# A change to a kernel

A Trainium2 kernel in Tile. Each change is traced through the code before it is run; then its result is given, and at the end why.

## The inputs

From the reference program:

~~~python
kernel_name = 'mk_adaln_d1_jaxref_r4_555c22'
~~~

The reference program's inputs, by name, type and shape:

~~~text
L0_attn_x: float32 [4, 512, 512]
L0_attn_Wq: float32 [512, 2048]
L0_attn_bq: float32 [2048]
L0_attn_Wk: float32 [512, 2048]
L0_attn_bk: float32 [2048]
L0_attn_Wv: float32 [512, 2048]
L0_attn_bv: float32 [2048]
L0_attn_Wo: float32 [2048, 512]
L0_attn_bo: float32 [512]
L0_ffn_gate_weight: float32 [8, 512]
L0_ffn_w_gate: float32 [8, 352, 512]
L0_ffn_w_up: float32 [8, 352, 512]
L0_ffn_w_down: float32 [8, 512, 352]
L0_ffn_sw_gate: float32 [704, 512]
L0_ffn_sw_up: float32 [704, 512]
L0_ffn_sw_down: float32 [512, 704]
L0_c: float32 [4, 512]
L0_wmod: float32 [512, 3072]
~~~

## The kernel

This version passes the check below. Parts that the changes do not touch are left out, as marked.

~~~python
from contextlib import ExitStack
import concourse.bass as bass
import concourse.tile as tile
from concourse import mybir
from concourse._compat import with_exitstack
from concourse.masks import make_causal_mask, make_identity
F32 = mybir.dt.float32
AF = mybir.ActivationFunctionType
ALU = mybir.AluOpType
AX = mybir.AxisListType
PSUM = bass.MemoryType.PSUM
P = 128
B, S, D = 4, 512, 512
H, DH = 16, 128
NE, F, NSH = 8, 352, 2
NC = D // P
NTB = S // P
GH = 4
NG = H // GH
# ... lines 20 to 27 left out
TOPK = 2
# ... lines 29 to 35 left out
SA, CA, GA, SB, CB, GB = range(6)
# ... lines 37 to 55 left out
):
# ... lines 57 to 59 left out
    const = ctx.enter_context(tc.tile_pool(name="const", bufs=1))
    psum = ctx.enter_context(tc.tile_pool(name="psum", bufs=2, space=PSUM))
    small = ctx.enter_context(tc.tile_pool(name="small", bufs=4))
    work = ctx.enter_context(tc.tile_pool(name="work", bufs=2))
    banks = ExitStack()
    attention = True
    psum2 = banks.enter_context(tc.tile_pool(name="psum2", bufs=1, space=PSUM))
    def bank(tag, name):
        if tag in ("ps", "pt"):
            return psum.tile([P, 512], F32, tag=tag, name=name)
        bufs = {"w": 3, "po": 1}.get(tag) if attention else 2
        return psum2.tile([P, 512], F32, tag=tag, bufs=bufs, name=name)
# ... lines 72 to 77 left out
    before = const.tile([P, P], F32, name="before")
    nc.gpsimd.affine_select(
# ... lines 80 to 82 left out
        fill=0.0,
# ... lines 84 to 87 left out
    rank = const.tile([P, NE], F32, name="rank")
    slot0 = const.tile([P, NE], F32, name="slot0")
    full = const.tile([P, B * NTB], F32, name="full")
    ltri = const.tile([P, NE, NE], F32, name="ltri")
    tileno = const.tile([P, NT], F32, name="tileno")
    nc.gpsimd.memset(ltri, 0.0)
    for e in range(NE):
        nc.gpsimd.memset(rank[:, e : e + 1], float(NE - e))
# ... lines 96 to 103 left out
    dram = ctx.enter_context(tc.tile_pool(name="dram", bufs=1, space=bass.MemoryType.DRAM))
    xs = dram.tile([NROW, D], F32, name="xs")
    ys = dram.tile([NT * P, D], F32, name="ys")
    cT = const.tile([P, NC, B], F32, name="cT")
    nc.sync.dma_start(out=cT, in_=cond)
    bqT = const.tile([P, H], F32, name="bqT")
    bkT = const.tile([P, H], F32, name="bkT")
    bvT = const.tile([P, H], F32, name="bvT")
    gwT = const.tile([P, NC, NE], F32, name="gwT")
    mod = const.tile([P, 2, NC, B], F32, name="mod")
    hots = [const.tile([P, B * NTB, NE], F32, name=f"hots_{k}") for k in range(TOPK)]
    cw = [const.tile([P, B * NTB], F32, name=f"cw_{k}") for k in range(TOPK)]
    slots = [const.tile([P, B * NTB], I32, name=f"slots_{k}") for k in range(TOPK)]
# ... lines 117 to 133 stand in the diff
        )
        return wm
    def modulate(sec, wm):
        pm = bank("ps", f"pm_{sec}")[:B, :]
        for c in range(NC):
            nc.tensor.matmul(
                pm, lhsT=cs[:, c, :], rhs=wm[:, c, :], start=(c == 0), stop=(c == NC - 1)
            )
        row = work.tile([B, D], F32, tag="gy", name=f"row_{sec}")
        if sec in (CA, CB):
            nc.vector.tensor_scalar_add(row, pm, 1.0)
        elif sec in (SA, SB):
            nc.vector.tensor_copy(row, pm)
        else:
            sgn = work.tile([B, D], F32, tag="gy", name=f"sgn_{sec}")
            nc.vector.tensor_scalar(sgn, pm, 0.0, 2.0, op0=ALU.is_ge, op1=ALU.mult)
# ... lines 150 to 154 left out
        if sec in (SA, CA):
            pt = bank("pt", f"pmt_{sec}")
            for c in range(NC):
                nc.tensor.transpose(
                    pt[:, c * B : (c + 1) * B], row[:, c * P : (c + 1) * P], ident[:B, :B]
                )
            nc.vector.tensor_copy(
                mod[:, sec].rearrange("p c b -> p (c b)"), pt[:, : NC * B]
            )
        else:
            nc.sync.dma_start(out=mod_rows[sec], in_=row)
    def spread(dst, sec, b=None):
        if b is None:
            src = mod_rows[sec].unsqueeze(0).to_broadcast([P, B, D])
        else:
            src = mod_rows[sec, b : b + 1, :].to_broadcast([P, D])
        nc.sync.dma_start(out=dst, in_=src)
    right = ExitStack()
# ... lines 173 to 192 stand in the diff
                op1=ALU.mult,
            )
        return xh
    def turned_block(b, n, xh, c):
        pt = bank("pt", f"pln_{n}_{b}_{c}")
        for t in range(NTB):
            nc.tensor.transpose(
# ... lines 200 to 217 stand in the diff
            for k in range(2)
        ]
        spread(rows[0], CB, b)
        spread(rows[1], SB, b)
        for t in range(NTB):
            nc.vector.tensor_mul(xh[:, t, :], xh[:, t, :], rows[0])
            nc.gpsimd.tensor_add(xh[:, t, :], xh[:, t, :], rows[1])
    def bc(a):
        return a.unsqueeze(2).to_broadcast([P, NTB, NE])
    def route(b, xh):
        def t8(tag):
# ... lines 229 to 254 stand in the diff
        nc.vector.tensor_reduce(red, sc, AX.X, ALU.add)
        nc.vector.reciprocal(red, red)
        nc.vector.tensor_tensor(sc, sc, bc(red), ALU.mult)
        blks = slice(b * NTB, (b + 1) * NTB)
        def top(k):
            best, first = t1(f"m{k}"), t1(f"f{k}")
            hot = hots[k][:, blks, :]
            nc.vector.tensor_reduce(best, sc, AX.X, ALU.max)
            nc.vector.tensor_tensor(hot, sc, bc(best), ALU.is_equal)
            nc.vector.tensor_tensor(
                hot, hot, rank.unsqueeze(1).to_broadcast([P, NTB, NE]), ALU.mult
            )
            nc.vector.tensor_reduce(first, hot, AX.X, ALU.max)
            nc.vector.tensor_tensor(hot, hot, bc(first), ALU.is_equal)
            return best, hot
        m1, hot1 = top(0)
        nc.vector.scalar_tensor_tensor(
            sc, hot1, -2.0, sc, op0=ALU.mult, op1=ALU.add
        )
        m2, hot2 = top(1)
        den = t1("den")
        nc.vector.tensor_add(den, m1, m2)
        nc.vector.tensor_scalar_add(den, den, 1e-20)
        nc.vector.reciprocal(den, den)
        nc.vector.tensor_mul(cw[0][:, blks], m1, den)
        nc.vector.tensor_mul(cw[1][:, blks], m2, den)
        yield
        hit = t8("hit")
# ... lines 283 to 286 left out
        pr = bank("pt", f"prk_{b}")[:, : NTB * NE]
# ... lines 288 to 297 left out
        nc.vector.tensor_tensor(
            at[:, blks, :],
            pr.rearrange("p (t e) -> p t e", e=NE),
            slot0.unsqueeze(1).to_broadcast([P, NTB, NE]),
            ALU.add,
        )
        for k, hot in ((0, hot1), (1, hot2)):
            mine, slot = t8("mine"), t1("slot")
            nc.vector.tensor_mul(mine, hot, at[:, blks, :])
            nc.vector.tensor_reduce(slot, mine, AX.X, ALU.add)
# ... lines 308 to 320 left out
    def plan_tiles(shp):
# ... lines 322 to 329 left out
        count = t("count", NE)
# ... lines 331 to 335 left out
        tiles = t("tiles", NE)
        nc.vector.tensor_reduce(tiles, begun, AX.X, ALU.add)
        upto = t("upto", NE, NE)
        nc.vector.tensor_tensor(upto, ltri, over(tiles, NE), ALU.mult)
        ends = t("ends", NE)
        nc.vector.tensor_reduce(ends, upto, AX.X, ALU.add)
        past = t("past", NT, NE)
        nc.vector.tensor_tensor(past, each(tileno, NE), over(ends, NT), ALU.is_ge)
        which = t("which", NT)
        nc.vector.tensor_reduce(which, past, AX.X, ALU.add)
        nc.vector.tensor_scalar_min(which, which, float(NE - 1))
        expert_of = t("expert_of", NT, dt=I32)
        nc.vector.tensor_copy(expert_of, which)
        step = t("step", NE)
        nc.vector.tensor_scalar(
            step, tiles, float(-P), float(CAP), op0=ALU.mult, op1=ALU.add
        )
        nc.vector.tensor_tensor(past, past, over(step, NT), ALU.mult)
        nc.vector.tensor_reduce(which, past, AX.X, ALU.add)
        nc.vector.scalar_tensor_tensor(
            which, tileno, float(P), which, op0=ALU.mult, op1=ALU.add
# ... lines 357 to 359 left out
        move = t("move", NE)
        nc.vector.tensor_sub(move, ends, tiles)
        nc.vector.scalar_tensor_tensor(
            move, move, float(P), slot0, op0=ALU.mult, op1=ALU.subtract
# ... lines 364 to 366 left out
        for k in range(TOPK):
            mine, row, found = t("mine", B * NTB, NE), t("row", B * NTB), t(f"rows{k}", B * NTB, dt=I32)
            nc.vector.tensor_mul(mine, hots[k], at)
            nc.vector.tensor_reduce(row, mine, AX.X, ALU.add)
            nc.vector.tensor_copy(found, row)
            rows.append(found)
# ... lines 373 to 379 left out
    def sums_of_b(eng, w):
        eng.tensor_sub(w[:, 4], w[:, 3], w[:, 1])
        eng.tensor_sub(w[:, 1], w[:, 1], w[:, 0])
        eng.tensor_sub(w[:, 5], w[:, 3], w[:, 1])
        eng.tensor_sub(w[:, 6], w[:, 5], w[:, 2])
    att = left.enter_context(tc.tile_pool(name="att", bufs=2))
    wts = right.enter_context(tc.tile_pool(name="wts", bufs=2, side="right"))
    def seven(name, n, mm, take):
        def product(k):
            w = bank("w", f"w{k}_{name}")[:, :n]
            mm(k - 1, w)
# ... lines 391 to 407 stand in the diff
    def load_wq(j):
        w = wts.tile([P, 7, 2, DH], F32, tag="wq", name="wq")
        nc.sync.dma_start(out=w[:, :4].rearrange("p q c n -> p (q c n)"), in_=wq[j])
        sums_of_a(nc.gpsimd, w)
        return w
    def load_wk(i):
        w = wts.tile([P, 7, 2, DH], F32, tag="wk", name="wk")
        nc.sync.dma_start(out=w[:, :4].rearrange("p q c n -> p (q c n)"), in_=wk[i])
        sums_of_a(nc.gpsimd, w)
        return w
    def load_wv(g):
        w = wts.tile([P, 7, 2, 2 * DH], F32, tag="wv", bufs=1, name="wv")
# ... lines 420 to 422 left out
    def load_wo(b, g):
        w = att.tile([P, 2, 7, HW], F32, tag="wo", bufs=1, name=f"wo_{b}_{g}")
        nc.sync.dma_start(
            out=w[:, :, :4, :].rearrange("p h q n -> p h (q n)"),
            in_=wo[g].rearrange("p (h q) -> p h q", h=2),
        )
        nc.gpsimd.tensor_mul(
            w[:, :, :4, :].rearrange("p h (k s) n -> p h k (s n)", k=2),
            w[:, :, :4, :].rearrange("p h (k s) n -> p h k (s n)", k=2),
            ga_bc[b].unsqueeze(1).unsqueeze(1).to_broadcast([P, 2, 2, D]),
        )
        sums_of_b(nc.gpsimd, w.rearrange("p h q n -> p q h n"))
        return w
    def project_q(b, j, w, qT):
        def mm(i, dst):
            sa, sb_ = PROD[i]
            for c in range(2):
                nc.tensor.matmul(
                    dst,
                    lhsT=w[:, sa, c, :],
                    rhs=h7[b][:, sb_, c, :],
                    start=c == 0,
                    stop=c == 1,
                )
# ... lines 447 to 458 stand in the diff
            {
                "p1": lambda o, p: nc.scalar.activation(o, p, AF.Identity, bias=bias),
                "u2": lambda o, p, u: nc.vector.tensor_add(o, p, u),
# ... lines 462 to 476 stand in the diff
                for c in range(2):
                    nc.tensor.matmul(
                        dst[:, q * HW : (q + 1) * HW],
                        lhsT=ws2[q][:, sa, c, :],
                        rhs=h7[b][:, sb_, c, :],
                        start=q == 0 and c == 0,
                        stop=q == 1 and c == 1,
                    )
        def out(r, s):
            return kT[:, :, r, s * HW : (s + 1) * HW]
        def by_pair(a):
            return a.rearrange("p (q n) -> p q n", q=2)
        def biased(o, p, biases, scale=1.0):
            for q in range(2):
                nc.scalar.activation(
                    o[:, q], p[:, q], AF.Identity, bias=biases[q], scale=scale
                )
        def add(o, p, u, scale=qscale):
            nc.vector.scalar_tensor_tensor(
                o, by_pair(p), scale, by_pair(u), op0=ALU.mult, op1=ALU.add
            )
# ... lines 498 to 512 stand in the diff
            {
                "p1": lambda o, p: biased(by_pair(o), by_pair(p), bias, qscale),
                "u2": lambda o, p, u: add(by_pair(o), p, u),
                "u3": u3,
                "p5": lambda o, p: nc.scalar.mul(o, p, qscale),
                "22": lambda p5, u3: nc.gpsimd.tensor_add(
# ... lines 519 to 529 stand in the diff
        def mm(k, dst):
            sa, sb_ = PROD[k]
            for t2 in range(2):
                for c in range(2):
                    nc.tensor.matmul(
                        dst[:, t2 * HW : (t2 + 1) * HW],
                        lhsT=h7[b][:, sb_, c, t2 * P : (t2 + 1) * P],
                        rhs=w[:, sa, c, :],
# ... lines 538 to 550 stand in the diff
            {
                "p1": lambda o, p: nc.scalar.copy(o, p),
                "u2": lambda o, p, u: nc.vector.tensor_add(o, p, u),
                "u3": lambda o, p, u: nc.vector.tensor_add(o, p, u),
                "p5": lambda o, p: nc.scalar.copy(o, p),
                "22": lambda p5, u3: nc.gpsimd.tensor_add(
# ... lines 557 to 564 stand in the diff
        def mm(k, dst):
            sa, sb_ = PROD[k]
            for t2 in range(2):
                for hp in range(2):
                    nc.tensor.matmul(
                        dst[:, t2 * HW : (t2 + 1) * HW],
                        lhsT=oSs[hp][:, sa, t2 * P : (t2 + 1) * P],
                        rhs=w[:, hp, sb_, :],
                        start=t2 == 0 and hp == 0,
                        stop=t2 == 1 and hp == 1,
                    )
        def into(r, s):
            return xres[b][:, 2 * r : 2 * r + 2, s * HW : (s + 1) * HW]
# ... lines 578 to 584 stand in the diff
            nc.vector.tensor_sub(into(1, 0), into(1, 0), halves(p))
            add(nc.gpsimd, 1, 0, u3)
# ... lines 587 to 593 stand in the diff
            {
                "p1": lambda o, p: nc.scalar.copy(o, p),
                "u2": lambda o, p, u: nc.vector.tensor_add(o, p, u),
                "u3": lambda o, p, u: nc.vector.tensor_add(o, p, u),
                "p5": lambda o, p: nc.scalar.copy(o, p),
                "22": lambda p5, u3: add(nc.gpsimd, 1, 1, p5, u3),
                "21": less,
                "11": first,
                "12": last,
            },
# ... lines 604 to 611 stand in the diff
            ps = bank("ps", f"ps_{name}_{i}")
            q0 = h * S + i * P
            nc.tensor.matmul(
                ps[:, :n],
                lhsT=qT[:, q0 : q0 + P],
                rhs=kT[:, u // 2, u % 2, :n],
                start=True,
                stop=True,
            )
# ... lines 621 to 638 stand in the diff
            pt = bank("pt", f"ppt_{name}_{js[0]}")
            at = 0
            for j in js:
                for i in range(j, NTB):
                    nc.tensor.transpose(
                        pt[:, at : at + P],
                        prob[:, QO[i] + j * P : QO[i] + (j + 1) * P],
                        ident,
# ... lines 647 to 661 stand in the diff
            )
        nc.scalar.activation(
            oS[:, u % 2 : 4 : 2, :],
            po.rearrange("p (s n) -> p s n", s=2),
            AF.Identity,
            bias=bvT[:, h : h + 1],
# ... lines 668 to 676 stand in the diff
    wq_t = [load_wq(0), load_wq(1)]
    wv_t = [load_wv(0)]
# ... lines 679 to 690 stand in the diff
        gbo = work.tile([P, D], F32, tag="gy", name=f"gbo_{b}")
        nc.gpsimd.tensor_mul(gbo, bo_bc, ga_bc[b])
# ... lines 693 to 776 stand in the diff
                        with_bias(0)
                        wos[0] = load_wo(0, 0)
                    if mods:
# ... lines 780 to 793 stand in the diff
                        out=xs[k * n * P : (k + 1) * n * P, :].rearrange(
                            "(p n) (c w) -> p (n c) w", p=P, w=P
                        ),
                        in_=nothing.unsqueeze(1).to_broadcast([P, n * NC, P]),
                    )
            if G == NGB - 1:
                right.close()
# ... lines 801 to 808 stand in the diff
    attention = False
    psum2 = banks.enter_context(tc.tile_pool(name="psum3", bufs=2, space=PSUM))
    gb_bc = moe.tile([P, B, D], F32, tag="gb_bc", bufs=1, name="gb_bc")
    sgu = ws.rearrange("p (w c f) -> p w c f", w=2, c=NC)
    sdn = moe.tile([P, len(SCH), D], F32, tag="sdn", bufs=1, name="sdn")
    def shared_hidden(b, k):
        f0, fn = SCH[k]
        pg = bank("pj", f"pga_{b}_{k}")
        pu = bank("ps", f"pup_{b}_{k}")
        for w, ps in enumerate((pg, pu)):
            for c in range(NC):
                nc.tensor.matmul(
                    ps[:fn, :],
                    lhsT=sgu[:, w, c, f0 : f0 + fn],
                    rhs=h2s[b][:, c, :],
                    start=(c == 0),
                    stop=(c == NC - 1),
                )
        sg = moe.tile([P, S], F32, tag="sg", name=f"sg_{b}_{k}")
        nc.scalar.activation(sg[:fn, :], pg[:fn, :], AF.Silu)
        hid = moe.tile([P, S], F32, tag="hid", bufs=len(SCH) + 1, name=f"hid_{b}_{k}")
        nc.vector.tensor_mul(hid[:fn, :], sg[:fn, :], pu[:fn, :])
        return hid
    def shared_down(b, hids):
        for t in range(NTB):
            pd = bank("po", f"pd_{b}_{t}")
            for k, (_, fn) in enumerate(SCH):
# ... lines 836 to 843 left out
            sy = work.tile([P, D], F32, tag="gy", name=f"sy_{bt}")
            nc.vector.tensor_mul(sy, pd, gb_bc[:, b, :])
            nc.gpsimd.tensor_add(xres[b][:, t, :], xres[b][:, t, :], sy)
            if b >= half:
                finish(bt)
    wgu = [moe.tile([P, EGU], F32, tag=f"wgu{j}", bufs=1, name=f"wgu{j}") for j in range(2)]
    wdn = [moe.tile([P, EW - EGU], F32, tag=f"wdn{j}", bufs=1, name=f"wdn{j}") for j in range(2)]
# ... lines 851 to 857 left out
    def load_in(i):
        expert[i] = e = nc.sync.value_load(
            expert_of[0:1, i : i + 1], min_val=0, max_val=NE - 1
# ... lines 861 to 878 left out
    def tile_in(i, xt):
        pt = bank("pt", f"pxt_{i}")
# ... lines 881 to 890 left out
        for k, ps in enumerate((pg, pu)):
# ... lines 892 to 905 left out
    def tile_turn(i, ht):
        pt = bank("pt", f"pht_{i}")
# ... lines 908 to 913 left out
        nc.scalar.copy(hT_t[:96, 2, :], pt[:96, 2 * P : 3 * P])
        return hT_t
    def tile_down(i, hT_t):
        py = bank("po", f"pyt_{i}")
        for k, (_, fn) in enumerate(FCH):
            nc.tensor.matmul(
                py,
                lhsT=hT_t[:fn, k, :],
                rhs=wdn[i % 2][:fn, k * D : (k + 1) * D],
# ... lines 923 to 925 left out
        yt = moe.tile([P, D], F32, tag="yt", name=f"yt_{i}")
        nc.scalar.copy(yt, py)
# ... lines 928 to 930 left out
    half = B // 2
    def finish(bt):
        b, t = divmod(bt, NTB)
        nc.sync.dma_start(out=out[b, t * P : (t + 1) * P, :], in_=xres[b][:, t, :])
    y_sb = []
    def fetch(n, bt):
        if not y_sb:
            y_sb.append(work.tile([P, 2, TOPK, D], F32, tag="xh", bufs=1, name="y_sb"))
# ... lines 939 to 946 left out
    def combine(n, bt):
        b, t = divmod(bt, NTB)
        y1, y2 = (y_sb[0][:, n % 2, k, :] for k in range(TOPK))
        nc.vector.tensor_scalar_mul(y1, y1, cw[0][:, bt : bt + 1])
        nc.vector.scalar_tensor_tensor(
            y2, y2, cw[1][:, bt : bt + 1], y1, op0=ALU.mult, op1=ALU.add
        )
        nc.vector.tensor_mul(y2, y2, gb_bc[:, b, :])
        nc.gpsimd.tensor_add(xres[b][:, t, :], xres[b][:, t, :], y2)
        if b < half:
            finish(bt)
    with tc.manual_schedule(engines={ENG.PE, ENG.DVE, ENG.Activation, ENG.SP}):
        def load_h2(b):
            h2s[b] = moe.tile([P, NC, S], F32, tag="h2", bufs=2, name=f"h2s_{b}")
            nc.sync.dma_start(out=h2s[b].rearrange("p c s -> p (c s)"), in_=h2[b])
        load_h2(0)
        nc.sync.dma_start(
            out=sdn.rearrange("p k d -> p (k d)"), in_=wshr[:, 2 * NC * FS :]
# ... lines 965 to 971 stand in the diff
        first, rest = steps[: len(steps) // 2], steps[len(steps) // 2 :]
        hids = {b: [] for b in range(B)}
        def shared(b, k):
            hids[b].append(shared_hidden(b, k))
            if k == 0 and b % half > 0:
                shared_down(b - 1, hids.pop(b - 1))
        for n, step in enumerate(first):
            shared(*step)
            if n == 0:
                xh = normed(B - 1, 2)
                by_rows(B - 1, xh)
            elif n == 2:
# ... lines 984 to 995 stand in the diff
                load_down(1)
            elif n == 10:
                xts = {0: load_rows(0), 1: load_rows(1)}
        shared_down(half - 1, hids.pop(half - 1))
        turned = {0: tile_in(0, xts.pop(0))}
        flat, made = {}, {}
        for i in range(NT + 1):
            if i < NT:
                ht = tile_hidden(i, turned.pop(i))
# ... lines 1005 to 1007 left out
                if i + 1 < NT:
                    turned[i + 1] = tile_in(i + 1, xts.pop(i + 1))
            if i >= 1:
                yt = tile_down(i - 1, flat.pop(i - 1))
# ... lines 1012 to 1017 left out
        for n, step in enumerate(rest):
# ... lines 1019 to 1021 left out
            elif n <= len(order) // 2:
# ... lines 1023 to 1026 left out
            shared(*step)
        shared_down(B - 1, hids.pop(B - 1))
# ... lines 1029 to 1031 left out
def kernel(**inputs):
    import numpy as np
    import concourse.bacc as bacc
    from concourse.bass_utils import run_bass_kernel_spmd
    a = {k.removeprefix("L0_"): np.asarray(v) for k, v in inputs.items()}
    def per_head(v):
        return v.reshape(H, DH).T
# ... lines 1039 to 1044 left out
    def chunked(w):
        return w.T.reshape(NC, P, w.shape[0]).transpose(1, 0, 2)
# ... lines 1047 to 1091 left out
    for name, v in given.items():
        v = np.ascontiguousarray(v)
        arrays[f"in_{name}_dram"] = v
        args.append(
            nc.dram_tensor(
# ... lines 1097 to 1099 left out
    args.append(nc.dram_tensor("out_0_dram", (B, S, D), F32, kind="ExternalOutput").ap())
# ... lines 1101 to 1104 left out
~~~

## The check

Each version is built for the chip and then run in the instruction-level simulator with its race detector on. The run must end, and the outputs must be finite and agree with the reference within bounds. A version can fail by a data race, a semaphore race, a deadlock, NaN or inf, wrong values, a read of memory that it has not written, or a refusal by the build. The simulator fills memory that was never written with NaN and refuses most reads of bytes that still belong to an earlier tile. Tile gives a tile its slot at its first write; tiles of one tag take their slots in the order in which the code first writes them, while other ready work may be reordered; a deadlock over slots is found when the kernel is built.

## Change 1, to the kernel above

~~~diff
--- before.py
+++ after.py
@@ -117,17 +117,14 @@
     at = const.tile([P, B * NTB, NE], F32, name="at")
     seen = const.tile([P, B * NTB + 1, NE], F32, name="seen")
     nc.gpsimd.memset(seen[:, 0, :], 0.0)
-    xr = dram.tile([B // 2, P, NTB * D], F32, name="xr")
+    xr = dram.tile([B - 1, P, NTB * D], F32, name="xr")
     h2 = dram.tile([B, P, NC * S], F32, name="h2")
     xres = {}
-    def load_x(b):
-        xres[b] = work.tile([P, NTB, D], F32, tag="xres", name=f"xres_{b}")
-        nc.sync.dma_start(out=xres[b], in_=x[b].rearrange("(t p) d -> p t d", p=P))
     mod_rows = dram.tile([6, B, D], F32, name="mod_rows")
     cs = small.tile([P, NC, B], F32, tag="cs", bufs=1, name="cs")
     nc.scalar.activation(cs, cT, AF.Silu)
     def load_wmod(pool, tag, sec):
-        wm = pool.tile([P, NC, D], F32, tag=tag, bufs=3 if tag == "qT" else 1, name=f"wm_{sec}")
+        wm = pool.tile([P, NC, D], F32, tag=tag, bufs=2 if tag == "kT" else 1, name=f"wm_{sec}")
         nc.sync.dma_start(
             out=wm,
             in_=wmod[:, sec * D : (sec + 1) * D].rearrange("(c p) n -> p c n", p=P),
@@ -173,20 +170,24 @@
     left = ExitStack()
     h2s = {}
     def normed(b, n):
+        if n == 1:
+            src = xh = late["first"]
+        else:
+            src = xres[b]
+            xh = work.tile([P, NTB, D], F32, tag="xh", bufs=1, name=f"xh_{n}_{b}")
         mv = small.tile([P, NTB, 2], F32, tag="mv", name=f"mv_{n}_{b}")
         for t in range(NTB):
             st = small.tile([P, 6], F32, tag="st", name=f"st_{n}_{b}_{t}")
-            nc.vector.bn_stats(st, xres[b][:, t, :])
+            nc.vector.bn_stats(st, src[:, t, :])
             nc.vector.bn_aggr(mv[:, t, :], st)
         rstd = small.tile([P, NTB], F32, tag="rstd", name=f"rstd_{n}_{b}")
         nc.vector.tensor_scalar_add(rstd, mv[:, :, 1], EPS)
         nc.vector.reciprocal(rstd, rstd)
         nc.scalar.activation(rstd, rstd, AF.Sqrt)
-        xh = work.tile([P, NTB, D], F32, tag="xh", bufs=1, name=f"xh_{n}_{b}")
         for t in range(NTB):
             nc.vector.tensor_scalar(
                 xh[:, t, :],
-                xres[b][:, t, :],
+                src[:, t, :],
                 mv[:, t, 0:1],
                 rstd[:, t : t + 1],
                 op0=ALU.subtract,
@@ -200,18 +201,17 @@
                 pt[:, t * P : (t + 1) * P], xh[:, t, c * P : (c + 1) * P], ident
             )
         return pt
-    def turn(b, xh, dst):
-        for c in range(NC):
-            pt = turned_block(b, 1, xh, c)
-            kh, c2 = divmod(c, 2)
-            nc.vector.tensor_scalar(
-                dst[:, 2 * kh : 2 * kh + 2, c2, :],
-                pt.rearrange("p (s w) -> p s w", s=2),
-                mod[:, CA, c, b : b + 1],
-                mod[:, SA, c, b : b + 1],
-                op0=ALU.mult,
-                op1=ALU.add,
-            )
+    def turn(b, c, xh, dst):
+        pt = turned_block(b, 1, xh, c)
+        kh, c2 = divmod(c, 2)
+        nc.vector.tensor_scalar(
+            dst[:, 2 * kh : 2 * kh + 2, c2, :],
+            pt.rearrange("p (s w) -> p s w", s=2),
+            mod[:, CA, c, b : b + 1],
+            mod[:, SA, c, b : b + 1],
+            op0=ALU.mult,
+            op1=ALU.add,
+        )
     def by_rows(b, xh):
         rows = [
             work.tile([P, D], F32, tag=f"rows{k}", bufs=1, name=f"rows{k}_{b}")
@@ -229,26 +229,36 @@
             return small.tile([P, NTB, NE], F32, tag=tag, bufs=2, name=f"{tag}_{b}")
         def t1(tag):
             return small.tile([P, NTB], F32, tag=tag, bufs=2, name=f"{tag}_{b}")
-        pl = bank("ps", f"prt_{b}")[:, : NTB * NE].rearrange("p (t e) -> p t e", e=NE)
+        sc, red = t8("sc"), t1("red")
+        hTs = {}
+        def logits(c):
+            pl = bank("w" if attention else "po", f"prt_{b}_{c}")[:, : NTB * NE]
+            for t in range(NTB):
+                nc.tensor.matmul(
+                    pl[:, t * NE : (t + 1) * NE],
+                    lhsT=hTs[c][:, t * P : (t + 1) * P],
+                    rhs=gwT[:, c, :],
+                    start=(t == 0),
+                    stop=(t == NTB - 1),
+                )
+            pl = pl.rearrange("p (t e) -> p t e", e=NE)
+            if c == 0:
+                nc.vector.tensor_copy(sc, pl)
+            else:
+                nc.vector.tensor_add(sc, sc, pl)
         for c in range(NC):
             pt = turned_block(b, 2, xh, c)
             if b + 1 < B:
-                hT = work.tile([P, S], F32, tag="gy", name=f"hT_{b}_{c}")
+                hTs[c] = work.tile([P, S], F32, tag="gy", name=f"hT_{b}_{c}")
             else:
-                hT = h2s[b][:, c, :]
-            nc.scalar.copy(hT, pt)
+                hTs[c] = h2s[b][:, c, :]
+            nc.scalar.copy(hTs[c], pt)
             if b + 1 < B:
-                nc.sync.dma_start(out=h2[b, :, c * S : (c + 1) * S], in_=hT)
-            for t in range(NTB):
-                nc.tensor.matmul(
-                    pl[:, t, :],
-                    lhsT=hT[:, t * P : (t + 1) * P],
-                    rhs=gwT[:, c, :],
-                    start=(c == 0 and t == 0),
-                    stop=(c == NC - 1 and t == NTB - 1),
-                )
-        sc, red = t8("sc"), t1("red")
-        nc.vector.tensor_copy(sc, pl)
+                nc.sync.dma_start(out=h2[b, :, c * S : (c + 1) * S], in_=hTs[c])
+            if c > 0:
+                logits(c - 1)
+            yield
+        logits(NC - 1)
         nc.vector.tensor_reduce(red, sc, AX.X, ALU.max)
         nc.vector.tensor_tensor(sc, sc, bc(red), ALU.subtract)
         nc.scalar.activation(sc, sc, AF.Exp)
@@ -391,17 +401,30 @@
             return w
         def tmp(k):
             return att.tile(
-                [P, S], F32, tag=k, bufs=2 if k == "u4" else 1, name=f"{k}_{name}"
-            )[:, :n]
-        p1, u2, u3, p5 = (tmp(k) for k in ("p1", "u2", "u3", "p5"))
+                [P, n], F32, tag=f"{k}_{n}", bufs=1, name=f"{k}_{name}"
+            )
+        p1, u2, u3 = (tmp(k) for k in ("p1", "u2", "u3"))
+        p5 = tmp("p5") if "p5" in take else None
         take["p1"](p1, product(1))
+        yield
         take["u2"](u2, product(6), p1)
+        yield
         take["u3"](u3, product(7), u2)
-        take["p5"](p5, product(5))
-        take["22"](p5, u3)
+        yield
+        w5 = product(5)
+        if "p5" in take:
+            take["p5"](p5, w5)
+        take["22"](p5 if "p5" in take else w5, u3)
+        u4 = None
+        if "u4" in take:
+            u4 = tmp("u4")
+            take["u4"](u4, p5 if "p5" in take else w5, u2)
+        yield
         take["21"](product(4), u3)
+        yield
         take["11"](product(2), p1)
-        take["12"](product(3), p5, u2, tmp)
+        yield
+        take["12"](product(3), *((p5, u2) if u4 is None else (u4,)))
     sbk = const.tile([P, H], F32, name="sbk")
     dbk = const.tile([P, H // 2], F32, name="dbk")
     dbq = const.tile([P, H // 2], F32, name="dbq")
@@ -447,12 +470,8 @@
         tokens = qT.rearrange("p (t j) -> p t j", j=H)
         def out(r, s):
             return tokens[:, s * HW : (s + 1) * HW, j + r * (H // 2)]
-        def last(p, p5, u2, tmp):
-            u4 = tmp("u4")
-            nc.gpsimd.tensor_add(u4, p5, u2)
-            nc.vector.tensor_add(out(0, 1), p, u4)
         bias, d = bqT[:, j : j + 1], dbq[:, j : j + 1]
-        seven(
+        yield from seven(
             f"q_{b}_{j}",
             HW,
             mm,
@@ -462,15 +481,14 @@
                 "u3": lambda o, p, u: nc.vector.scalar_tensor_tensor(
                     o, p, d, u, op0=ALU.add, op1=ALU.add
                 ),
-                "p5": lambda o, p: nc.scalar.copy(o, p),
-                "22": lambda p5, u3: nc.gpsimd.tensor_add(out(1, 1), p5, u3),
+                "22": lambda p, u3: nc.vector.tensor_add(out(1, 1), p, u3),
+                "u4": lambda o, p, u2: nc.vector.tensor_add(o, p, u2),
                 "21": lambda p, u3: nc.vector.tensor_sub(out(1, 0), u3, p),
                 "11": lambda p, p1: nc.vector.tensor_add(out(0, 0), p, p1),
-                "12": last,
+                "12": lambda p, u4: nc.vector.tensor_add(out(0, 1), p, u4),
             },
         )
-    def project_k(b, g, ws2):
-        kT = att.tile([P, 2, 2, S], F32, tag="kT", bufs=1, name=f"kT_{b}_{g}")
+    def project_k(b, g, ws2, kT):
         def mm(k, dst):
             sa, sb_ = PROD[k]
             for q in range(2):
@@ -498,15 +516,11 @@
         i = g * 2
         bias = [sbk[:, 2 * k : 2 * k + 1] for k in (i, i + 1)]
         d = [dbk[:, k : k + 1] for k in (i, i + 1)]
-        def last(p, p5, u2, tmp):
-            u4 = tmp("u4")
-            nc.gpsimd.tensor_add(u4, p5, u2)
-            add(out(0, 1), p, u4)
         def u3(o, p, u):
-            ub = att.tile([P, S], F32, tag="u4", bufs=2, name=f"u4_{b}_{g}")
+            ub = att.tile([P, S], F32, tag="u4_512", bufs=1, name=f"ub_{b}_{g}")
             biased(by_pair(ub), by_pair(u), d)
             add(by_pair(o), p, ub)
-        seven(
+        yield from seven(
             f"k_{b}_{g}",
             S,
             mm,
@@ -519,11 +533,11 @@
                     out(1, 1), by_pair(p5), by_pair(u3)
                 ),
                 "21": lambda p, u3: add(out(1, 0), p, u3, -qscale),
+                "u4": lambda o, p5, u2: nc.gpsimd.tensor_add(o, p5, u2),
                 "11": lambda p, p1: add(out(0, 0), p, p1),
-                "12": last,
+                "12": lambda p, u4: add(out(0, 1), p, u4),
             },
         )
-        return kT
     def halves(a):
         return a.rearrange("p (t n) -> p t n", t=2)
     def project_v(b, g, w, v):
@@ -538,13 +552,9 @@
                         start=t2 == 0 and c == 0,
                         stop=t2 == 1 and c == 1,
                     )
-        def last(p, p5, u2, tmp):
-            u4 = tmp("u4")
-            nc.gpsimd.tensor_add(u4, p5, u2)
-            nc.vector.tensor_add(out(0, 1), halves(p), halves(u4))
         def out(r, s):
             return v[:, 2 * s : 2 * s + 2, r * HW : (r + 1) * HW]
-        seven(
+        yield from seven(
             f"v_{b}_{g}",
             S,
             mm,
@@ -557,8 +567,9 @@
                     out(1, 1), halves(p5), halves(u3)
                 ),
                 "21": lambda p, u3: nc.vector.tensor_sub(out(1, 0), halves(u3), halves(p)),
+                "u4": lambda o, p5, u2: nc.gpsimd.tensor_add(o, p5, u2),
                 "11": lambda p, p1: nc.vector.tensor_add(out(0, 0), halves(p), halves(p1)),
-                "12": last,
+                "12": lambda p, u4: nc.vector.tensor_add(out(0, 1), halves(p), halves(u4)),
             },
         )
     def project_out(b, g, oSs, w):
@@ -578,7 +589,7 @@
         def add(eng, r, s, *terms):
             for t in terms:
                 eng.tensor_add(into(r, s), into(r, s), halves(t))
-        def last(p, p5, u2, tmp):
+        def last(p, p5, u2):
             add(nc.vector, 0, 1, p)
             add(nc.gpsimd, 0, 1, p5, u2)
         def less(p, u3):
@@ -587,7 +598,7 @@
         def first(p, p1):
             add(nc.vector, 0, 0, p)
             add(nc.gpsimd, 0, 0, p1)
-        seven(
+        yield from seven(
             f"o_{b}_{g}",
             S,
             mm,
@@ -604,8 +615,7 @@
         )
     QO = [i * (i + 1) // 2 * P for i in range(NTB)]
     KO = [0, 512, 896, 1152]
-    def scores(name, u, h, qT, kT):
-        prob = att.tile([P, 10 * P], F32, tag="prob", name=f"prob_{name}")
+    def scores(name, u, h, qT, kT, prob):
         rsum = small.tile([P, NTB], F32, tag="rsum", name=f"rsum_{name}")
         for i in range(NTB):
             n = (i + 1) * P
@@ -621,18 +631,17 @@
             nc.vector.tensor_add(ps[:, n - P : n], ps[:, n - P : n], cmask)
             nmax = small.tile([P, 1], F32, tag="nmax", name=f"nmax_{name}_{i}")
             nc.vector.tensor_reduce(nmax, ps[:, :n], AX.X, ALU.max, negate=True)
+            blk = prob[:, QO[i] : QO[i] + n]
             nc.scalar.activation(
-                prob[:, QO[i] : QO[i] + n],
-                ps[:, :n],
-                AF.Exp,
-                bias=nmax,
-                accum_out=rsum[:, i : i + 1],
-            )
-        nc.vector.reciprocal(rsum, rsum)
-        for i in range(NTB):
-            blk = prob[:, QO[i] : QO[i] + (i + 1) * P]
-            nc.vector.tensor_scalar_mul(blk, blk, rsum[:, i : i + 1])
-        return prob
+                blk, ps[:, :n], AF.Exp, bias=nmax, accum_out=rsum[:, i : i + 1]
+            )
+            if i + 1 == NTB:
+                nc.vector.reciprocal(rsum, rsum)
+                for k in range(NTB):
+                    blk = prob[:, QO[k] : QO[k] + (k + 1) * P]
+                    nc.scalar.mul(blk, blk, rsum[:, k : k + 1])
+            else:
+                yield
     def attend(name, u, h, prob, v, oS):
         probT = att.tile([P, 10 * P], F32, tag="probT", bufs=1, name=f"probT_{name}")
         for js in ((0,), (1,), (2, 3)):
@@ -647,15 +656,16 @@
                     )
                     at += P
             dst = probT[:, KO[js[0]] : KO[js[0]] + at]
-            if js[0] == 0:
+            if js[0] != 1:
                 nc.vector.tensor_copy(dst, pt[:, :at])
             else:
                 nc.scalar.copy(dst, pt[:, :at])
+            yield
         po = bank("po", f"po_{name}")
         for j in range(NTB):
             nc.tensor.matmul(
                 po[:, j * P :],
-                lhsT=v[:, j, u * DH : (u + 1) * DH],
+                lhsT=v()[:, j, u * DH : (u + 1) * DH],
                 rhs=probT[:, KO[j] : KO[j] + (NTB - j) * P],
                 start=(j == 0),
                 stop=(j == NTB - 1),
@@ -668,9 +678,18 @@
         )
         if u % 2 == 1:
             sums_of_a(nc.gpsimd, oS)
-    wm = load_wmod(work, "xh", SA)
-    load_x(0)
-    wm2 = load_wmod(att, "v", CA)
+    h7, ga_bc, late = {}, {}, {}
+    def load_first(b):
+        late["first"] = work.tile([P, NTB, D], F32, tag="xh", bufs=1, name=f"xh_1_{b}")
+        nc.sync.dma_start(
+            out=late["first"], in_=x[b].rearrange("(t p) d -> p t d", p=P)
+        )
+    def load_x(b):
+        xres[b] = work.tile([P, NTB, D], F32, tag="xres", bufs=1, name=f"xres_{b}")
+        nc.sync.dma_start(out=xres[b], in_=x[b].rearrange("(t p) d -> p t d", p=P))
+    wm = load_wmod(att, "v", SA)
+    load_first(0)
+    wm2 = load_wmod(att, "kT", CA)
     for dst, src in ((bqT, bq), (bkT, bk), (bvT, bv), (gwT, router)):
         nc.sync.dma_start(out=dst, in_=src)
     wk_t = [load_wk(0), load_wk(1)]
@@ -679,12 +698,15 @@
     nc.vector.tensor_scalar_mul(sbk, bkT, qscale)
     nc.vector.tensor_sub(dbk, sbk[:, 1:H:2], sbk[:, 0:H:2])
     nc.vector.tensor_sub(dbq, bqT[:, H // 2 :], bqT[:, : H // 2])
-    h7, ga_bc = {}, {}
     bo_bc = const.tile([P, D], F32, name="bo_bc")
-    def quadrants(b, xh):
+    def quadrants(b):
         h7[b] = att.tile([P, 7, 2, HW], F32, tag="h7", bufs=1, name=f"h7_{b}")
-        turn(b, xh, h7[b])
-        sums_of_b(nc.vector, h7[b])
+        for c in range(NC):
+            turn(b, c, late["first"], h7[b])
+            if c == NC - 1:
+                sums_of_b(nc.vector, h7[b])
+            else:
+                yield
     def with_bias(b):
         ga_bc[b] = att.tile([P, D], F32, tag="ga_bc", bufs=1, name=f"ga_bc_{b}")
         spread(ga_bc[b], GA, b)
@@ -693,84 +715,125 @@
         for t in range(NTB):
             nc.gpsimd.tensor_add(xres[b][:, t, :], xres[b][:, t, :], gbo)
     NGB = B * NG
-    vs, oSs, wos = {}, {}, {}
+    kTs, vs, oSs, wos, qTs = {}, {}, {}, {}, {}
     def next_k(G):
         b, g = divmod(G, NG)
-        kT = project_k(b, g, [wk_t.pop(0), wk_t.pop(0)])
+        kTs[G] = att.tile([P, 2, 2, S], F32, tag="kT", name=f"kT_{b}_{g}")
+        yield from project_k(b, g, [wk_t.pop(0), wk_t.pop(0)], kTs[G])
         if G + 1 < NGB:
             wk_t.extend(load_wk(2 * ((g + 1) % NG) + q) for q in range(2))
-        return kT
-    def next_q(b, j, qT):
-        project_q(b, j, wq_t.pop(0), qT)
+    def next_q(b, j):
+        if j == 0:
+            qTs[b] = att.tile([P, H * S], F32, tag="qT", bufs=1, name=f"qT_{b}")
+        yield from project_q(b, j, wq_t.pop(0), qTs[b])
         if j + 2 < H // 2 or b + 1 < B:
             wq_t.append(load_wq((j + 2) % (H // 2)))
+    def queries(b):
+        return in_order(*(next_q(b, j) for j in range(H // 2)))
     def next_v(G):
         b, g = divmod(G, NG)
         vs[G] = att.tile([P, NTB, GH * DH], F32, tag="v", bufs=1, name=f"v_{G}")
-        project_v(b, g, wv_t.pop(0), vs[G])
+        yield from project_v(b, g, wv_t.pop(0), vs[G])
         if G + 1 < NGB:
             wv_t.append(load_wv((g + 1) % NG))
     def next_o(G):
-        project_out(*divmod(G, NG), oSs.pop(G), wos.pop(G))
-        if G + 1 < NGB:
+        yield from project_out(*divmod(G, NG), oSs.pop(G), wos.pop(G))
+        if (G + 1) % NG:
             wos[G + 1] = load_wo(*divmod(G + 1, NG))
+    def first_half(G, u, prob):
+        b, g = divmod(G, NG)
+        yield from scores(f"{G}_{u}", u, g * GH + u, qTs[b], kTs[G], prob)
     def second_half(G, u, prob):
         if u % 2 == 0:
             oSs.setdefault(G, []).append(
                 att.tile([P, 7, HW], F32, tag="oS", name=f"oS_{G}_{u}")
             )
         h = G % NG * GH + u
-        attend(f"{G}_{u}", u, h, prob, vs[G], oSs[G][-1])
-    def queries(b):
-        return att.tile([P, H * S], F32, tag="qT", bufs=1, name=f"qT_{b}")
-    late = {}
-    def second_norm(b, step):
-        if step == 0:
-            late["xh"] = normed(b, 2)
-            by_rows(b, late["xh"])
-            if b < B // 2:
-                nc.sync.dma_start(out=xr[b], in_=xres[b].rearrange("p t d -> p (t d)"))
-        elif step == 1:
-            late["routing"] = route(b, late["xh"])
-            next(late["routing"])
-        else:
-            next(late["routing"])
+        yield from attend(f"{G}_{u}", u, h, prob, lambda: vs[G], oSs[G][-1])
+    def second_norm(b):
+        xh = normed(b, 2)
+        by_rows(b, xh)
+        if b < B - 1:
+            nc.sync.dma_start(out=xr[b], in_=xres[b].rearrange("p t d -> p (t d)"))
+        yield
+        yield from route(b, xh)
+    def by_turns(*gens):
+        gens = list(gens)
+        while gens:
+            for gen in list(gens):
+                if next(gen, gens) is gens:
+                    gens.remove(gen)
+                yield
+    def in_order(*gens):
+        for gen in gens:
+            while next(gen, gens) is not gens:
+                yield
+            yield
+    def weave(main, n, fill, count):
+        done = 0
+        for k in range(n):
+            next(main, None)
+            while done * n < count * (k + 1):
+                done += 1
+                next(fill, None)
+    def drain(gen):
+        for _ in gen:
+            pass
+    SEVEN = 7
     with tc.manual_schedule(engines={ENG.PE}):
         modulate(SA, wm)
         modulate(CA, wm2)
-        quadrants(0, normed(0, 1))
+        normed(0, 1)
+        drain(quadrants(0))
+        load_x(0)
         nc.sync.dma_start(out=bo_bc, in_=bo.to_broadcast([P, D]))
-        kT = next_k(0)
-        qT = queries(0)
-        for j in range(H // 2):
-            next_q(0, j, qT)
+        drain(next_k(0))
+        weave(queries(0), 8 * SEVEN, next_v(0), SEVEN)
         mods = [GA, SB, CB, GB]
         wm = load_wmod(work, "xh", mods[0])
         pending = None
+        fill = iter(())
         for G in range(NGB):
             b, g = divmod(G, NG)
             for u in range(GH):
-                prob = scores(f"{G}_{u}", u, g * GH + u, qT, kT)
-                if u == 1 and g > 0:
-                    next_o(G - 1)
-                elif u == 3 and G + 1 < NGB:
-                    if g + 1 == NG:
-                        qT_next = queries(b + 1)
-                    kT = next_k(G + 1)
+                prob = att.tile([P, 10 * P], F32, tag="prob", name=f"prob_{G}_{u}")
+                parts = [first_half(G, u, prob)]
                 if pending is not None:
-                    second_half(*pending)
+                    parts.append(second_half(*pending))
                 pending = (G, u, prob)
+                count = 0
                 if u == 0:
-                    next_v(G)
+                    fill = next_k(G + 1) if g == 0 else iter(())
+                    count = 2
+                elif u == 1 and g > 0:
+                    fill = in_order(next_v(G), next_o(G - 1))
+                    count = 2 * SEVEN
+                elif u == 2 and g == 3 and b + 1 < B:
+                    fill = in_order(quadrants(b + 1), next_k(G + 1))
+                    count = NC
+                elif u == 2 and 0 < g < 3:
+                    fill = next_k(G + 1)
+                    count = 3
+                else:
+                    count = 4 if g < 3 else SEVEN
+                if g == 0 and b > 0 and u < 3:
+                    if u == 0:
+                        late["second"] = second_norm(b - 1)
+                        next(late["second"])
+                    elif u == 1:
+                        fill = by_turns(fill, late["second"])
+                        count = 5
+                    else:
+                        count = 9
+                main = by_turns(*parts)
+                weave(main, 4 * len(parts), fill, count)
+                if u == 3 or (u == 1 and g > 0):
+                    drain(fill)
+                    fill = iter(())
                 if g == 3 and u == 3 and b + 1 < B:
-                    qT = qT_next
-                    for j in range(H // 2):
-                        if j == 2:
-                            second_half(*pending)
-                            pending = None
-                        elif j == 4:
-                            next_o(G)
-                        next_q(b + 1, j, qT)
+                    long = in_order(second_half(*pending), next_o(G), next_v(G + 1))
+                    weave(queries(b + 1), 8 * SEVEN, long, 4 + 2 * SEVEN)
+                    pending = None
                 if mods:
                     modulate(mods[0], wm)
                     if mods.pop(0) == GA:
@@ -780,14 +843,13 @@
                         wm = load_wmod(work, "xh", mods[0])
                 if b + 1 < B:
                     if (g, u) == (1, 2):
-                        load_x(b + 1)
-                    elif (g, u) == (2, 0):
-                        late["first"] = normed(b + 1, 1)
-                    elif (g, u) == (3, 1):
-                        quadrants(b + 1, late["first"])
-                        with_bias(b + 1)
-                if b > 0 and g == 0 and u < 3:
-                    second_norm(b - 1, u)
+                        load_first(b + 1)
+                    elif (g, u) == (2, 1):
+                        normed(b + 1, 1)
+                if b > 0 and (g, u) == (0, 3):
+                    load_x(b)
+                    with_bias(b)
+                    wos[G] = load_wo(b, 0)
                 if 1 <= G <= NFILL // GH + 1 and GH * (G - 1) + u < NFILL:
                     k, n = GH * (G - 1) + u, NROW // P // NFILL
                     nc.sync.dma_start(
@@ -801,8 +863,8 @@
         shp = right.enter_context(tc.tile_pool(name="shared", bufs=1, side="right"))
         ws = shp.tile([P, 2 * NC * FS], F32, name="ws")
         nc.sync.dma_start(out=ws, in_=wshr[:, : 2 * NC * FS])
-        second_half(*pending)
-        next_o(NGB - 1)
+        drain(second_half(*pending))
+        drain(next_o(NGB - 1))
     left.close()
     banks.close()
     moe = left.enter_context(tc.tile_pool(name="moe", bufs=2, reuse_waits="tile"))
@@ -965,7 +1027,7 @@
         )
         spread(gb_bc, GB)
         load_h2(1)
-        for b in range(half):
+        for b in range(B - 1):
             xres[b] = moe.tile([P, NTB, D], F32, tag=f"xr{b}", bufs=1, name=f"xr_{b}")
             nc.sync.dma_start(out=xres[b].rearrange("p t d -> p (t d)"), in_=xr[b])
         steps = [(b, k) for b in range(B) for k in range(len(SCH))]
@@ -984,12 +1046,13 @@
                 h2s[B - 1] = moe.tile([P, NC, S], F32, tag="h2b", bufs=1, name="h2s_last")
                 routing = route(B - 1, xh)
                 next(routing)
-            elif n == 5:
+            elif 2 < n < 7:
+                next(routing)
+            elif n == 7:
                 next(routing)
                 expert_of, row_of, rows = plan_tiles(shp)
-            elif n == 6:
                 load_h2(2)
-            elif n == 7:
+            elif n == 8:
                 load_in(0)
                 load_in(1)
                 load_down(0)
~~~

### Trace

1. The diff, in order.
- `xr` grows to B-1 planes; `load_x` moves down. In `load_wmod`, tag "kT" gets 2 bufs.
- `normed`: for n == 1 it works in place on `late["first"]` (tag "xh"). `turn` handles one c per call.
- `route`: a generator; logits go one bank per c ("w" or "po") and are summed into `sc`.
- `seven`: a generator, with temporaries tagged by width and an optional `p5`/`u4`. The four projections follow.
- `scores`/`attend` become generators; `prob` is passed in; scaling moves to `nc.scalar.mul`; `v()` is read late.
- Driver: `by_turns`, `in_order`, `weave`, `drain`; "xres" has 1 buf, "kT" 2.
- MoE: three `xr` loads, and `next(routing)` spread over n = 3..7.

2. Generator counts. `seven` yields after products 1, 6, 7, 5, 4 and 2, so six yields and an ending seventh call. `in_order` yields once more at the end of each generator, so each costs 7 calls, which is SEVEN. `scores` yields for i = 0, 1, 2 and ends on call 4; `attend` yields three times and ends on call 4. `weave(main, 4 * len(parts), ...)` therefore finishes the main work. The long weave has 4 + 7 + 7 = 18 fill calls, equal to `4 + 2 * SEVEN`, against 56 query calls. Both finish.

3. Is `v()` read before it is written? At g > 0, u = 1, main has 8 calls and count is 14. Before main call 8 the fill has satisfied `done * 8 < 14 * 7`, so done = 13. `next_v(G)` took the first 7, so every write of `vs[G]` precedes the `lhsT=v()[:, j, ...]` matmuls in the code. For g = 0, `next_v` ran in the query weave. The old v was last read by `second_half(G-1, 3)`, in u = 0 or first in `long`. The single slot is free.

4. The same count shows a tight place: does `oS` deadlock? When main call 8 writes `oS_G_0`, `next_o(G-1)` has done 6 of 7 steps, and both "oS" slots still belong to G-1. Its product 3 reads `oSs[hp][:, sa, ...]` later in PE order. The first write of `oS_G_0` is the ACT evacuation of `po`; it waits for that release. PE needs only a "w" bank for product 3, and the preceding "w" tiles are drained by DVE and GpSimd in `first` and `less`. Nothing PE must do first waits on this `po` evacuation, since the next "po" comes at u = 2. Only PE is fixed in order here (`manual_schedule(engines={ENG.PE})`). The chain is finite: product 3, release, evacuation.

5. kT. `next_k(G+1)` starts at u = 0 (g = 0) or u = 2 (g = 1, 2, and g = 3 after the four `quadrants` calls), and `drain(fill)` at u = 3 ends it before `scores(G+1, 0)`. At g = 0 and b > 0 it sits inside `by_turns(fill, late["second"])`, also drained. Two slots hold G and G+1; `wm2` used one before kT_0. The wk pairs are popped on the first call and reloaded after the last, so no list is short.

6. Temporaries. Can two width-512 sevens overlap? In the loop, fills are `next_k` alone or by turns with `second_norm`, v then o, or quadrants then k; in the query weaves the fill is `next_v(0)` alone or `long`, with o then v, beside queries, which use 256. No. Inside k, `ub` (tag "u4_512") is read in step 3 before `u4` is first written in step 4. For q, `w5` feeds two DVE adds, each with one PSUM input; the GpSimd `u4` adds of k and v read the SBUF `p5`. `project_out` has no "u4" key, so `last(p, p5, u2)` gets its two arguments.

7. xh, xres and h7. `late["first"]` is loaded at (1,2), normed at (2,1) and read by `quadrants` at (3,2). The earlier xh of `second_norm(b-1)` ends within (0,2), before the drain at (0,3); for b = 0 the last `wm` ends with GB at G = 0. `load_x(b)` runs at (0,3), after `second_norm(b-1)` has read `xres` and stored it to `xr`, and after `next_o` of the previous batch. `with_bias(b)` and `wos[G]` follow it, and `next_o(4)` pops `wos[4]` at G = 5. h7 of b+1 is written at (3,2), after `next_v` of g = 3 drained at u = 1 and its k ended earlier.

8. `route`. `hTs[c]` and `hTs[c-1]` fill the two "gy" slots; `logits(c-1)` precedes the yield, so `hTs[c+1]` finds a freed slot. No other gy tile comes between: `mods` is empty by then, and `with_bias` follows the drain. Each bank starts with `start=(t == 0)`, which clears bits over the bank; t = 1..3 overwrite their own columns, as the Trainium skill's page "PSUM — Partial Sum Buffer" gives the rule. The per-c sums then add in `sc`.

9. MoE calls. Yields: four for c, one before `hit`, and one at the end, implied by the old bare second `next`, though its line is left out. n = 2 takes c0; n = 3..6 take c1, c2, c3 and the middle; n = 7 takes the end, then `plan_tiles`, before `load_in(0)` at n = 8. `load_h2(2)` at n = 7 reuses the slot of b = 0 provided SCH has at most seven chunks; the width NSH*F = 704 makes six if they are 128 wide. `xr` planes 0..2 are stored by `second_norm(0..2)` and loaded into three tags; batch 3 stays in `work`.

10. Space. PSUM in attention: ps 2, pt 2, w 3, po 1 = 8 banks. SBUF change: xres -8192, kT +8192, temporaries 12288 to 14336, so +2048 bytes. In bytes, att: h7 14336, v 8192, kT 16384, qT 32768, temporaries 14336, wo 14336, ga_bc 2048, prob 10240, probT 5120, oS 14336 = 132096. work: xres 8192, xh 8192, gy 4096, rows 4096 = 24576. wts: 3 × 14336 = 43008. Sum 199680 of about 212992, leaving 13312. Printed const tiles, masks included, come to about 7.1 KB and small tiles to about 2 KB. Roughly 4 KB remains for left-out tiles. It appears to fit, but is not provable. In MoE, work loses 8192 and moe gains 8192.

11. `nc.scalar.mul(blk, blk, rsum[:, k : k + 1])` passes a [P,1] scale. The ScalarE page allows a per-partition pointer as scale. `rsum` has all four columns when the reciprocal runs, at i = 3. In-place `normed` takes statistics before its elementwise overwrite.

12. Weighing. No fault was found on any printed line. The riskiest access is the first write of `oS_G_0` beside the unfinished `next_o(G-1)`; product 3's independence from that `po` evacuation closes it. What remains is the left-out SBUF total and a slot cycle not seen here. The forecast is a pass.

Verdict before the run: it passes the check (chance of passing: 80 in 100).

### Result

The version passed the check. It also gave the right result on a Trainium2 chip.

## Why change 1 passed

A near version deadlocked:

~~~text
DeadlockException: Deadlock detected!
Tile wv_727 (needed by I-728, InstDMACopy from kernel.py::442) is waiting for a slot of tag 'wv' (without tag= or offset=, a tile's tag is its name) of pool 'wts' (bufs=1); all of that tag's slots are held by wv_239.
Tile wm_3_853 (needed by I-854, InstDMACopy from kernel.py::128) is waiting for a slot of tag 'xh' of pool 'work' (bufs=1); all of that tag's slots are held by wm_2_773.
Tile p1_q_0_1_448 (needed by I-455, InstActivation from kernel.py::478) is waiting for a slot of tag 'p1' of pool 'att' (bufs=1); all of that tag's slots are held by p1_v_0_0_406.
[cut]
~~~

From that version to this one:

~~~diff
--- before.py
+++ after.py
@@ -402,7 +402,8 @@
         def tmp(k):
             return att.tile(
-                [P, S], F32, tag=k, bufs=2 if k == "u4" else 1, name=f"{k}_{name}"
-            )[:, :n]
-        p1, u2, u3, p5 = (tmp(k) for k in ("p1", "u2", "u3", "p5"))
+                [P, n], F32, tag=f"{k}_{n}", bufs=1, name=f"{k}_{name}"
+            )
+        p1, u2, u3 = (tmp(k) for k in ("p1", "u2", "u3"))
+        p5 = tmp("p5") if "p5" in take else None
         take["p1"](p1, product(1))
         yield
@@ -517,5 +518,5 @@
         d = [dbk[:, k : k + 1] for k in (i, i + 1)]
         def u3(o, p, u):
-            ub = att.tile([P, S], F32, tag="u4", bufs=2, name=f"u4_{b}_{g}")
+            ub = att.tile([P, S], F32, tag="u4_512", bufs=1, name=f"ub_{b}_{g}")
             biased(by_pair(ub), by_pair(u), d)
             add(by_pair(o), p, ub)
@@ -803,5 +804,5 @@
                 count = 0
                 if u == 0:
-                    fill = keys = next_k(G + 1) if g < 3 else iter(())
+                    fill = next_k(G + 1) if g == 0 else iter(())
                     count = 2
                 elif u == 1 and g > 0:
@@ -812,8 +813,8 @@
                     count = NC
                 elif u == 2 and 0 < g < 3:
-                    fill = keys
-                    count = 2
+                    fill = next_k(G + 1)
+                    count = 3
                 else:
-                    count = 3 if g < 3 else SEVEN
+                    count = 4 if g < 3 else SEVEN
                 if g == 0 and b > 0 and u < 3:
                     if u == 0:
~~~

The easiest break is a `seven` temporary held across another `seven`. During `weave(queries(0), 8 * SEVEN, next_v(0), SEVEN)` one v call follows q calls 1, 9, 17, 25, 33, 41 and 49. So `p1` of v is live until its product 2, after q call 41, while q_0_1 wants its `p1` at q call 8. The tag `f"{k}_{n}"` gives q (n = 256) and v (n = 512) separate slots.

The near version used `tag=k`. Its message names the pair: `p1_q_0_1_448` waits for tag 'p1', held by `p1_v_0_0_406`. PE's fixed order puts v's releasing product behind q products that cannot proceed; the three "w" banks fill. The waits of `wv_727` and `wm_3_853` likely follow from this.

Width does not separate k from v or o, all 512. There the near version's `fill = keys = next_k(G + 1) if g < 3` left k suspended after two of its seven calls while u = 1 ran v and o, for g = 1 and 2. Starting `next_k(G + 1)` at u = 2 keeps 512-wide sevens in sequence; that half alone was not run.

The deciding rule comes from the code, with the slot wait from the message: a one-slot tag must not have its next first write ahead, in forced PE order, of the holder's last read when PE cannot reach that read until the write is done.

The trace in hindsight. Step 6 decided it, asking whether two 512-wide sevens overlap and noting that q uses 256, though briefly and without running the weave.
Step 4 is false in "drained by DVE and GpSimd": GpSimd cannot touch PSUM; in `first` and `less` DVE alone reads the "w" tiles, and GpSimd adds the SBUF `p1` and `u3`.
Step 5 is false in "g=3 after the four `quadrants` calls" at u = 2: `count = NC` is 4, all spent on `quadrants`, so `next_k` starts at u = 3.
Step 10's 199680 bytes recounts; its small, const and left-out allowance was an estimate, and the build settles it. Step 9 assumed the unprinted final yield and SCH; the passing run is consistent with both.

To carry over. When generators are interleaved under a fixed PE order, list every one-slot tag they share and check that no suspended generator holds it while another must write it. Here tags split by width cover q beside v, and sequencing covers k, v and o.
